# A change to a kernel

A Trainium2 kernel in raw Bass for eight cores. Each change is traced through the code before it is run; then its result is given, and at the end why.

## The inputs

From the reference program:

~~~python
kernel_name = 'mk_seq_postln_d1_jaxref_r8_9bd5e5'
_drawn_inputs = setup_inputs
def setup_inputs(seed: int=0):
    np.random.seed(seed)
    _w = jnp.asarray
    def _L0_attn_setup():
        import jax, jax.numpy as jnp
        import numpy as np
        B, S, E, H = (2, 256, 128, 16)
        D = E // H
        key = jax.random.key(seed)
        k1, k2, k3 = jax.random.split(key, 3)
        x = jax.random.normal(k1, (B, S, E), dtype=jnp.float32)
        lim_qkv = np.sqrt(6.0 / (E + 3 * E)).astype(np.float32)
        lim_out = np.sqrt(6.0 / (E + E)).astype(np.float32)
        w_qkv = jax.random.uniform(k2, (E, 3 * E), jnp.float32, -lim_qkv, lim_qkv)
        w_out = jax.random.uniform(k3, (E, E), jnp.float32, -lim_out, lim_out)
        return {'x': x, 'w_qkv': w_qkv, 'w_out': w_out}
    _L0_attn_in = _L0_attn_setup()
    def _L0_ffn_setup():
        import jax, jax.numpy as jnp
        import numpy as np
        E, H, I, K = (8, 128, 256, 2)
        B, S = (4, 256)
        key = jax.random.key(seed)
        k1, k2, k3, k4 = jax.random.split(key, 4)
        x = jax.random.normal(k1, (B, S, H), dtype=jnp.float32)
        router_w = jax.random.uniform(k2, (E, H), dtype=jnp.float32, minval=-1.0, maxval=1.0) / np.sqrt(H).astype(np.float32)
        w13 = jax.random.normal(k3, (E, H, 2 * I), dtype=jnp.float32) * 0.02
        w2 = jax.random.normal(k4, (E, I, H), dtype=jnp.float32) * 0.02
        return {'x': x, 'router_w': router_w, 'w13': w13, 'w2': w2}
    _L0_ffn_in = _L0_ffn_setup()
    _d = {'L0_attn_x': _L0_attn_in['x'], 'L0_attn_w_qkv': _L0_attn_in['w_qkv'], 'L0_attn_w_out': _L0_attn_in['w_out'], 'L0_ffn_router_w': _L0_ffn_in['router_w'], 'L0_ffn_w13': _L0_ffn_in['w13'], 'L0_ffn_w2': _L0_ffn_in['w2']}
    _x0 = _d['L0_attn_x']
    _d['L0_attn_x'] = jax.random.normal(jax.random.fold_in(jax.random.key(seed), 1), (4, 1024, 128), dtype=_x0.dtype)
    del _x0
    return _d
def setup_inputs(seed=0):
    import zlib
    import numpy as np
    out = dict(_drawn_inputs(seed))
    spreads = {}
    factors = {'L0_ffn_router_w': 8.0, 'L0_ffn_w13': 8.0, 'L0_ffn_w2': 8.0}
    for name, (base, spread) in spreads.items():
        noise = np.random.default_rng([zlib.crc32(name.encode()), seed]).standard_normal(out[name].shape)
        drawn = base * np.exp(spread * noise) if base else spread * noise
        out[name] = jnp.asarray(drawn.astype(out[name].dtype))
    for name, factor in factors.items():
        out[name] = (out[name] * factor).astype(out[name].dtype)
    return out
~~~

## The kernel

This version passes the check below. Parts that the changes do not touch are left out, as marked.

~~~python
from contextlib import ExitStack
import concourse.bass as bass
from concourse import mybir
F32 = mybir.dt.float32
BF16 = mybir.dt.bfloat16
F32R = mybir.dt.float32r
U32 = mybir.dt.uint32
ALU = mybir.AluOpType
ACT = mybir.ActivationFunctionType
AX_X = mybir.AxisListType.X
CORES = 8
P = 128
B, S, E = 4, 1024, 128
H, D = 16, 8
OWN = B * S // CORES
BANK = 512
GROUPS = 2
G = OWN // GROUPS
GT = G // P
KEY_TILES = S // P
PAIRS = H // 2
PGS = GROUPS * PAIRS
QH = 4
QUADS = GROUPS * H // QH
ENTRIES = QUADS * KEY_TILES
SCALE = float(D) ** -0.5
EPS = 1e-5
PARTS = 2
Q_PART = [0, 0, 1]
K_PART = [0, 1, 0]
TERMS = len(Q_PART)
STRIDE = TERMS + 1
SLOT = STRIDE * D
SLOTS = P // SLOT
DEPTH = H // SLOTS
ROW_GROUPS = [(0, 1), (1, 2), (2, 4)]
AHEAD = 13
UNITS = 2 * GT
LAG = 2
PBUF = 4
VCOLS = 32
NX, NI = 8, 256
TAKEN = 2
BLOCKS = NI // P
STEPS = GROUPS * NX
POOL_STEPS = STEPS - 2
DLAG = 4
HLAG = 2
HIN, HBUF = 3, 6
NORMS = 2 * GROUPS * GT
MINUS_ONES = -1.0058441162109375
def slot_of(pair):
    quad, odd = divmod(pair, 2)
    return 2 * (quad % 2), 2 * (quad // 2) + odd
def head_columns():
    head_at = {}
    for pair in range(PAIRS):
        slot, at = slot_of(pair)
        for head in range(2):
            head_at[slot + head, at] = 2 * pair + head
    return [head_at[slot, at] * D + d for half in range(0, DEPTH, 2) for slot in range(SLOTS) for d in range(D) for at in range(half, half + 2)]
def rows_of_heads():
    return [[float(row // SLOT), float(row % SLOT)] for row in range(P)]
def fill_order():
    fills = []
    for n in range(-AHEAD, ENTRIES):
        if n >= 0:
            fills.append(("scores", n))
        if n + AHEAD < ENTRIES:
            fills.append(("maxima", n + AHEAD))
    return fills
FILLS = fill_order()
FILL_OF = {fill: i for i, fill in enumerate(FILLS)}
BUFFERS = 3
def buffer_of(kind, n):
    return (FILL_OF[kind, n] + BUFFERS - 1) % BUFFERS
def fill_before(kind, n):
    i = FILL_OF[kind, n] - BUFFERS
    return FILLS[i] if i >= 0 else None
def turn_step(pg):
    return (pg + 1) * UNITS - AHEAD
def pair_turned_at(n):
    return [pg for pg in range(PGS) if turn_step(pg) == n]
def need(engine, semaphore, count):
    if count > 0:
        engine.wait_ge(semaphore, count)
def post_ln_block(nc, head_rows, xT, xres, w_qkv, w_out, router_t, w13, w2, out):
    share_scratch = nc.dram_tensor("share_scratch", (GROUPS, NX * GT, P), F32).ap()
    with ExitStack() as ctx:
        def sb(name, shape, dt=F32):
            return ctx.enter_context(nc.sbuf_tensor(name, shape, dt))
        def bank(name, columns=BANK):
            return ctx.enter_context(nc.psum_tensor(name, [P, columns], F32))
        def sem(name):
            return ctx.enter_context(nc.semaphore(name))
# ... lines 96 to 99 left out
        expert = sb("expert", [P, NX])
        wqkv_sb = sb("wqkv_sb", [P, 3 * E])
        wout_sb = sb("wout_sb", [P, E])
        router_sb = sb("router_sb", [P, NX])
        w13_hi = sb("w13_hi", [P, NX, 2 * NI], F32R)
        w13_lo = sb("w13_lo", [P, NX, 2 * NI], F32R)
        w2_hi = sb("w2_hi", [P, NX, BLOCKS, E], F32R)
        w2_lo = sb("w2_lo", [P, NX, BLOCKS, E], F32R)
        w13_in = sb("w13_in", [P, WBUF, 2 * NI])
        w2_in = sb("w2_in", [P, WBUF, BLOCKS, E])
        head_rows_sb = sb("head_rows_sb", [P, 2])
        QX = sb("QX", [P, DEPTH, OWN], F32R)
        KX = sb("KX", [P, DEPTH, S], F32R)
        VX = sb("VX", [P, KEY_TILES, H, VCOLS])
        probs = sb("probs", [P, PBUF, QH, G])
        maxima = sb("maxima", [P, 2, 2, 2, GT])
# ... lines 116 to 139 left out
        shares_sb = sb("shares_sb", [NX * GT, P])
        share_in = sb("share_in", [P, GROUPS, NX, G])
        out_sb = sb("out_sb", [P, GROUPS, GT, E])
        early = ExitStack()
        xT_sb = early.enter_context(nc.sbuf_tensor("xT_sb", [P, S], F32))
        q_parts = early.enter_context(nc.sbuf_tensor("q_parts", [P, PARTS, OWN], F32R))
        k_parts = early.enter_context(nc.sbuf_tensor("k_parts", [P, PARTS, S], F32R))
        early.close()
        silu_sb = sb("silu_sb", [P, 2, BLOCKS, G])
        hT = sb("hT", [P, HIN, BLOCKS, G])
        hT_hi = sb("hT_hi", [P, HBUF, BLOCKS, G], F32R)
        hT_lo = sb("hT_lo", [P, HBUF, BLOCKS, G], F32R)
        yT_sb = sb("yT_sb", [P, G])
        wide = [bank(f"wide{i}", 2 * BANK) for i in range(BUFFERS)]
        psO = bank("psO")
        psM = bank("psM")
        psB = wide[0:2]
        psY = [wide[2][:, g * BANK:g * BANK + G] for g in range(GROUPS)]
        y_turned_in = [psM, psO]
        wqkv_in, x_in = [sem(f"{name}_weights_in") for name in "qkv"], [sem(f"x_in{i}") for i in range(2)]
        head_rows_in = sem("head_rows_in")
        weights_in, xres_in = sem("weights_in"), sem("xres_in")
        experts_in = [sem(f"experts_in{e}") for e in range(NX)]
        w_high, w_split = sem("w_high"), sem("w_split")
        ident_step, ident_ready, ident_rounded = sem("ident_step"), sem("ident_ready"), sem("ident_rounded")
        constants_ready, vx_ready = sem("constants_ready"), sem("vx_ready")
        q_cleared, kx_cleared = sem("q_cleared"), sem("kx_cleared")
        projected, v_projected, v_kept = sem("projected"), sem("v_projected"), sem("v_kept")
        part_high, part_low = sem("part_high"), sem("part_low")
        k_rows_in, q_rows_in = ([sem(f"{name}_rows_in{i}") for i in range(len(ROW_GROUPS))] for name in "kq")
        keys_scored, max_done, row_max_ready = sem("keys_scored"), sem("max_done"), sem("row_max_ready")
        split_step, max_split, max_turned = sem("split_step"), sem("max_split"), sem("max_turned")
        shift_copied, shift_in = sem("shift_copied"), sem("shift_in")
        scores_ready, exp_done, pv_done = sem("scores_ready"), sem("exp_done"), sem("pv_done")
        out_copied, out_turned, normalized = sem("out_copied"), sem("out_turned"), sem("normalized")
        att_turned, attT_ready, proj_ready = sem("att_turned"), sem("attT_ready"), sem("proj_ready")
        residual_ready, var_ready, root_ready = sem("residual_ready"), sem("var_ready"), sem("root_ready")
        x1_ready, x1_turned = sem("x1_ready"), sem("x1_turned")
        x1T_ready, x1T_high, x1T_split = sem("x1T_ready"), sem("x1T_high"), sem("x1T_split")
        logits_ready, shifted_ready, ranked_ready, router_exp = sem("logits_ready"), sem("shifted_ready"), sem("ranked_ready"), sem("router_exp")
        gates_ready, shares_turned = sem("gates_ready"), sem("shares_turned")
        shares_copied, shares_stored = sem("shares_copied"), sem("shares_stored")
        shares_in = [sem(f"shares_in{g}") for g in range(GROUPS)]
        dve_step = sem("dve_step")
        gate_ready, up_ready, silu_done, up_used = sem("gate_ready"), sem("up_ready"), sem("silu_done"), sem("up_used")
        h_done, h_high, h_split, last_split = sem("h_done"), sem("h_high"), sem("h_split"), sem("last_split")
        y_ready, y_copied, y_turned = sem("y_ready"), sem("y_copied"), sem("y_turned")
        out_ready, out_stored = sem("out_ready"), sem("out_stored")
        SPLITS = [(k_parts[:, :, 0:BANK], wide[0][:, 0:BANK]), (k_parts[:, :, BANK:S], wide[0][:, BANK:2 * BANK]), (q_parts[:, :, :], psO[:, :])]
        K_SPLITS, ALL_SPLITS = 2, 3
        part_ready = [part_high, part_low]
        def lay_rows(engine, i, t, tile, parts, part, splits, laid):
            first, last = ROW_GROUPS[i]
            columns, pitch = parts.shape[2], parts.shape[1] * parts.shape[2]
            rows = tile[t:t + 1, first:first + 1, :].bitcast(F32)
            source = parts[first // 2 * (P // 2) + first % 2:, part, :].bitcast(F32)
            every = 2 // (last - first)
            engine.wait_ge(part_ready[part], splits)
            engine.dma_start(bass.AP(rows.tensor, rows.offset, [[STRIDE * DEPTH * columns, P // STRIDE], [columns, last - first], [1, columns]]),
                             bass.AP(source.tensor, source.offset, [[every * pitch, P // 2 // every], [1, columns]])).then_inc(laid[i], 16)
        def lay_q(engine, i, t):
            lay_rows(engine, i, t, QX, q_parts, Q_PART[t], ALL_SPLITS, q_rows_in)
        def lay_k(engine, i, t):
            lay_rows(engine, i, t, KX, k_parts, K_PART[t], K_SPLITS, k_rows_in)
        Q_TERMS = list(range(TERMS))
        K_TERMS = sorted(range(TERMS), key=lambda t: K_PART[t])
        block = ctx.enter_context(nc.Block())
        @block.sync
        def _(sp):
            sp.dma_start(wqkv_sb[:, E:2 * E], w_qkv[:, E:2 * E]).then_inc(wqkv_in[1], 16)
            sp.dma_start(xT_sb[:, 0:BANK], xT[:, 0:BANK]).then_inc(x_in[0], 16)
            sp.dma_start(wqkv_sb[:, 0:E], w_qkv[:, 0:E]).then_inc(wqkv_in[0], 16)
            sp.dma_start(xT_sb[:, BANK:S], xT[:, BANK:S]).then_inc(x_in[1], 16)
            sp.dma_start(wqkv_sb[:, 2 * E:3 * E], w_qkv[:, 2 * E:3 * E]).then_inc(wqkv_in[2], 16)
            sp.dma_start(head_rows_sb[:, :], head_rows).then_inc(head_rows_in, 16)
            def load_expert(e):
                sp.dma_start(w13_in[:, e % WBUF, :], w13[e]).then_inc(experts_in[e], 16)
                sp.dma_start(w2_in[:, e % WBUF, :, :], w2[e].rearrange("(k p) h -> p k h", p=P)).then_inc(experts_in[e], 16)
            for e in range(WBUF):
                load_expert(e)
            sp.wait_ge(kx_cleared, 1)
            sp.wait_ge(q_cleared, 1)
            for i in range(len(ROW_GROUPS)):
                for t in K_TERMS:
                    lay_k(sp, i, t)
                if i > 0:
                    for t in Q_TERMS:
                        lay_q(sp, i, t)
            sp.dma_start(wout_sb[:, :], w_out).then_inc(weights_in, 16)
            sp.dma_start(router_sb[:, :], router_t).then_inc(weights_in, 16)
            sp.dma_start(xres_sb[:, :, :, :], xres.rearrange("p (g t h) -> p g t h", g=GROUPS, t=GT)).then_inc(xres_in, 16)
            def load_shift(pg):
                g, pair = divmod(pg, PAIRS)
                slot, at = slot_of(pair)
                sp.wait_ge(shift_copied, pg + 1)
                for head in range(2):
                    row = (slot + head) * SLOT + TERMS
                    first = QX[row:row + 1, at:at + 1, g * G:(g + 1) * G].bitcast(F32)
                    sp.dma_start(bass.AP(first.tensor, first.offset, [[STRIDE * DEPTH * OWN, PARTS], [P, GT], [1, P]]),
                                 shift_sb[head * PARTS * GT:(head + 1) * PARTS * GT, :].bitcast(F32)).then_inc(shift_in, 16)
            def spread_shares(g):
                sp.wait_ge(shares_copied, g + 1)
                sp.dma_start(share_scratch[g], shares_sb[:, :]).then_inc(shares_stored, 16)
                sp.wait_ge(shares_stored, (g + 1) * 16)
                for first, last in ((0, 2), (2, NX)):
                    row = share_scratch[g:g + 1, first * GT:last * GT, :].rearrange("o r p -> o (r p)")
                    sp.dma_start(share_in[:, g, first:last, :].rearrange("p e t -> p (e t)"),
                                 row.to_broadcast([P, (last - first) * G])).then_inc(shares_in[g], 16)
            for pg in range(PGS):
                load_shift(pg)
                if pg < NX - WBUF:
                    e = WBUF + pg
                    sp.wait_ge(w_split, e - WBUF + 1)
                    load_expert(e)
            for g in range(GROUPS):
                spread_shares(g)
            for g in range(GROUPS):
                sp.wait_ge(out_ready, g + 1)
                sp.dma_start(out[:, g * GT * E:(g + 1) * GT * E].rearrange("p (t h) -> p t h", t=GT),
                             out_sb[:, g, :, :]).then_inc(out_stored, 16)
            sp.wait_ge(out_stored, GROUPS * 16)
        @block.gpsimd
        def _(pool):
            nc.gpsimd.memset(KX[:, :, :].rearrange("p a t -> p (a t)").bitcast(F32), -1.0).then_inc(kx_cleared, 1)
            nc.gpsimd.memset(ident[:, :], 0.0).then_inc(ident_step, 1)
            pool.wait_ge(ident_step, 1)
            nc.gpsimd.affine_select(out=ident[:, :], in_=ident[:, :], compare_op=ALU.not_equal, fill=1.0, base=0,
                                    pattern=[[-1, P]], channel_multiplier=1).then_inc(ident_step, 1)
            pool.wait_ge(ident_step, 2)
            nc.gpsimd.tensor_copy(ident_bf[:, :], ident[:, :]).then_inc(ident_ready, 1)
            nc.gpsimd.memset(VX[:, :, :, :], 0.0).then_inc(ident_step, 1)
            pool.wait_ge(ident_step, 3)
            nc.gpsimd.memset(VX[:, :, :, D:D + 1], 1.0).then_inc(vx_ready, 1)
            pool.wait_ge(q_cleared, 1)
            for t in Q_TERMS:
                lay_q(pool, 0, t)
            nc.gpsimd.memset(minus_half[:, :], -0.5)
            for e in range(NX):
                nc.gpsimd.memset(expert[:, e:e + 1], float(e))
            nc.gpsimd.memset(shares[:, :, :], 0.0).then_inc(constants_ready, 1)
            def low_weights(e):
                pool.wait_ge(w_high, e + 1)
                nc.gpsimd.tensor_tensor(w13_lo[:, e, :], w13_in[:, e % WBUF, :], w13_hi[:, e, :].bitcast(F32), ALU.subtract)
                nc.gpsimd.tensor_tensor(w2_lo[:, e, :, :], w2_in[:, e % WBUF, :, :], w2_hi[:, e, :, :].bitcast(F32),
                                        ALU.subtract).then_inc(w_split, 1)
            def split_max(pg):
                k = pg % 2
                pool.wait_ge(row_max_ready, pg + 1)
                need(pool, max_turned, pg - 1)
                nc.gpsimd.tensor_copy(max_parts[:, k, :, 0, :], row_max[:, k]).then_inc(split_step, 1)
                pool.wait_ge(split_step, pg + 1)
                nc.gpsimd.tensor_tensor(max_parts[:, k, :, 1, :], row_max[:, k], max_parts[:, k, :, 0, :].bitcast(F32), ALU.subtract).then_inc(max_split, 1)
            def root(n):
                pool.wait_ge(var_ready, n + 1)
                blocks = slice(n * GT, (n + 1) * GT)
                nc.gpsimd.tensor_tensor(var[:, 0, blocks], moment[:, blocks, 1], minus_half[:, blocks], ALU.pow).then_inc(root_ready, 1)
            def low_tokens(g):
                pool.wait_ge(x1T_high, g + 1)
                nc.gpsimd.tensor_tensor(x1T_lo[:, g, :], x1T_sb[:, :], x1T_hi[:, g, :].bitcast(F32), ALU.subtract).then_inc(x1T_split, 1)
            def low_hidden(f):
                pool.wait_ge(h_high, f + 1)
                nc.gpsimd.tensor_tensor(hT_lo[:, f % HBUF], hT[:, f % HIN], hT_hi[:, f % HBUF].bitcast(F32), ALU.subtract).then_inc(h_split, 1)
            for pg in range(PGS):
                split_max(pg)
                if pg == PGS - 2:
                    root(0)
                if pg < NX:
                    low_weights(pg)
            low_tokens(0)
            for f in range(POOL_STEPS):
                if f == 0:
                    root(1)
                if f == 1:
                    low_tokens(1)
                low_hidden(f)
            root(2)
            root(3)
        @block.tensor
        def _(pe):
            def project(i):
                half, which = ((0, 1), (1, 1), (0, 0))[i]
                pe.wait_ge(wqkv_in[which], 16)
                pe.wait_ge(x_in[half], 16)
                nc.tensor.matmul(SPLITS[i][1], wqkv_sb[:, which * E:(which + 1) * E], xT_sb[:, half * BANK:(half + 1) * BANK],
                                 start=True, stop=True).then_inc(projected, 1)
            for i in range(len(SPLITS)):
                project(i)
            pe.wait_ge(wqkv_in[2], 16)
            for u in range(KEY_TILES):
                nc.tensor.matmul(wide[1][:, u * P:(u + 1) * P], xT_sb[:, u * P:(u + 1) * P], wqkv_sb[:, 2 * E:3 * E],
                                 start=True, stop=True).then_inc(v_projected, 1)
            def buffer_free(kind, n):
                former = fill_before(kind, n)
                if former is not None:
                    pe.wait_ge(exp_done if former[0] == "scores" else max_done, former[1] + 1)
            def score_max(m):
                pg, v = divmod(m, UNITS)
                g, pair = divmod(pg, PAIRS)
                tile, half = divmod(v, 2)
                slot, at = slot_of(pair)
                for i, (first, last) in enumerate(ROW_GROUPS):
                    if (g, v) == (0, 0) and slot == 0 and at == first:
                        pe.wait_ge(k_rows_in[i], TERMS * 16)
                        pe.wait_ge(q_rows_in[i], TERMS * 16)
                if m == 1:
                    pe.wait_ge(part_low, 2)
                if m == 2:
                    pe.wait_ge(v_kept, 2)
                buffer_free("maxima", m)
                target = wide[buffer_of("maxima", m)]
                for head in range(2):
                    rows = slice((slot + head) * SLOT, (slot + head + 1) * SLOT)
                    token = g * G + tile * P
                    last = nc.tensor.matmul(target[:, head * BANK:(head + 1) * BANK], QX[rows, at, token:token + P],
                                            KX[rows, at, half * BANK:(half + 1) * BANK], start=True, stop=True)
                last.then_inc(keys_scored, 1)
            def score(n):
                quad, tile = divmod(n, KEY_TILES)
                g, quad = divmod(quad, QUADS // GROUPS)
                if tile == 0:
                    pe.wait_ge(shift_in, (n // KEY_TILES + 1) * QH * 16)
                buffer_free("scores", n)
                target = wide[buffer_of("scores", n)]
                for k in range(QH // 2):
                    slot, at = slot_of(quad * QH // 2 + k)
                    for head in range(2):
                        rows = slice((slot + head) * SLOT, (slot + head + 1) * SLOT)
                        last = nc.tensor.matmul(target[:, head * BANK + k * G:head * BANK + (k + 1) * G], KX[rows, at, tile * P:(tile + 1) * P],
                                                QX[rows, at, g * G:(g + 1) * G], start=True, stop=True)
                last.then_inc(scores_ready, 1)
            def times_v(n):
                i, tile = divmod(n, KEY_TILES)
                quad = i % (QUADS // GROUPS)
                pe.wait_ge(exp_done, n + 1)
                if tile == 0:
                    need(pe, out_copied, i)
                cols = slice(i % 2 * G, (i % 2 + 1) * G)
                for h in range(QH):
                    last = nc.tensor.matmul(psO[h * VCOLS:(h + 1) * VCOLS, cols], VX[:, tile, quad * QH + h, :], probs[:, n % PBUF, h % 2 * 2 + h // 2, :],
                                            start=(tile == 0), stop=(tile == KEY_TILES - 1))
                last.then_inc(pv_done, 1)
            misc_reader = []
            def take_misc(reader, count):
                if misc_reader:
                    pe.wait_ge(*misc_reader.pop())
                misc_reader.append((reader, count))
            def turn_max(pg):
                take_misc(shift_copied, pg + 1)
                pe.wait_ge(max_split, pg + 1)
                nc.tensor.transpose(psM[0:2 * PARTS * GT, 0:P],
                                    max_parts[:, pg % 2].rearrange("p h a t -> p (h a t)").bitcast(F32), ident[:, :]).then_inc(max_turned, 1)
            def turn_out(i):
                take_misc(normalized, i + 1)
                pe.wait_ge(out_copied, i + 1)
                for t in range(GT):
                    last = nc.tensor.transpose(psM[:, t * P:(t + 1) * P], oT_sb[:, t * P:(t + 1) * P], ident[:, :])
                last.then_inc(out_turned, 1)
            def turn_att(g):
                take_misc(attT_ready, g + 1)
                pe.wait_ge(normalized, (g + 1) * QUADS // GROUPS)
                for t in range(GT):
                    last = nc.tensor.transpose(psM[:, t * P:(t + 1) * P], att_sb[:, g, t, :], ident[:, :])
                last.then_inc(att_turned, 1)
            def project_out(g):
                take_misc(residual_ready, g + 1)
                if g == 0:
                    pe.wait_ge(weights_in, 2 * 16)
                for t in range(GT):
                    last = nc.tensor.matmul(psM[:, t * P:(t + 1) * P], attT_sb[:, t * P:(t + 1) * P], wout_sb[:, :], start=True, stop=True)
                last.then_inc(proj_ready, 1)
            def turn_x1(g):
                take_misc(x1T_ready, g + 1)
                pe.wait_ge(x1_ready, g + 1)
                for t in range(GT):
                    last = nc.tensor.transpose(psM[:, t * P:(t + 1) * P], x1_sb[:, t, :], ident[:, :])
                last.then_inc(x1_turned, 1)
            def route(g):
                take_misc(ranked_ready, g + 1)
                for t in range(GT):
                    last = nc.tensor.matmul(psM[:, t * NX:(t + 1) * NX], x1T_sb[:, t * P:(t + 1) * P], router_sb[:, :], start=True, stop=True)
                last.then_inc(logits_ready, 1)
            def turn_shares(g):
                take_misc(shares_copied, g + 1)
                pe.wait_ge(gates_ready, g + 1)
                nc.tensor.transpose(psM[:, 0:P], shares[:, :, :].rearrange("p e t -> p (e t)"), ident[:, :]).then_inc(shares_turned, 1)
            def turn_y(g):
                if g == 0:
                    take_misc(out_ready, 1)
                pe.wait_ge(y_copied, g + 1)
                for t in range(GT):
                    last = nc.tensor.transpose(y_turned_in[g][:, t * P:(t + 1) * P], yT_sb[:, t * P:(t + 1) * P], ident[:, :])
                last.then_inc(y_turned, 1)
            pe.wait_ge(part_low, 3)
            for n in range(-AHEAD, ENTRIES + LAG):
                if 0 <= n < ENTRIES:
                    score(n)
                if n + AHEAD < ENTRIES:
                    score_max(n + AHEAD)
                if n >= LAG:
                    times_v(n - LAG)
                for pg in pair_turned_at(n):
                    if pg == 0:
                        pe.wait_ge(ident_ready, 1)
                    turn_max(pg)
                if n > KEY_TILES and n % KEY_TILES == LAG + 3 and n < ENTRIES:
                    turn_out(n // KEY_TILES - 1)
                if n == MID + 4:
# ... lines 447 to 455 left out
            def three_passes(target, high, low, high_t, low_t):
                nc.tensor.matmul(target, high, high_t, start=True, stop=False)
                nc.tensor.matmul(target, high, low_t, start=False, stop=False)
                return nc.tensor.matmul(target, low, high_t, start=False, stop=True)
            def gate_or_up(f, which):
                g, e = divmod(f, NX)
                tokens = x1T_hi[:, g, :], x1T_lo[:, g, :]
                for blk in range(BLOCKS):
                    cols = slice(which * NI + blk * P, which * NI + (blk + 1) * P)
                    at = which * BANK + blk * G
                    last = three_passes(psB[f % 2][:, at:at + G], w13_hi[:, e, cols], w13_lo[:, e, cols], *tokens)
                return last
            def gate(f):
                if f % NX == 0:
                    pe.wait_ge(x1T_split, f // NX + 1)
                need(pe, silu_done, f - 1)
                gate_or_up(f, 0).then_inc(gate_ready, 1)
            def up(f):
                need(pe, up_used, f - 1)
                gate_or_up(f, 1).then_inc(up_ready, 1)
            def down(f):
                g, e = divmod(f, NX)
                y_bank = psY[g]
                if e == 0:
                    nc.tensor.matmul(y_bank, ident_r[:, :], x1T_hi[:, g, :], start=True, stop=False)
                    nc.tensor.matmul(y_bank, ident_r[:, :], x1T_lo[:, g, :], start=False, stop=False)
                pe.wait_ge(h_high, f + 1)
                for blk in range(BLOCKS):
                    for weights in (w2_hi, w2_lo):
                        nc.tensor.matmul(y_bank, weights[:, e, blk, :], hT_hi[:, f % HBUF, blk, :], start=False, stop=False)
                if f < POOL_STEPS:
                    pe.wait_ge(h_split, f + 1)
                else:
                    pe.wait_ge(last_split, f - POOL_STEPS + 1)
                for blk in range(BLOCKS):
                    last = nc.tensor.matmul(y_bank, w2_hi[:, e, blk, :], hT_lo[:, f % HBUF, blk, :], start=False,
                                            stop=(e == NX - 1 and blk == BLOCKS - 1))
                last.then_inc(y_ready, 1)
            pe.wait_ge(exp_done, ENTRIES)
            pe.wait_ge(w_split, NX)
            pe.wait_ge(max_done, ENTRIES)
            pe.wait_ge(ident_rounded, 1)
            for f in range(STEPS + DLAG):
                if f < STEPS:
                    gate(f)
                if f == 0:
# ... lines 502 to 520 left out
        def _(act):
            def high_part(i):
                parts, source = SPLITS[i]
                act.wait_ge(projected, i + 1)
                nc.scalar.copy(parts[:, 0, :], source).then_inc(part_high, 1)
            def keep_v(half):
                tiles = KEY_TILES // 2
                act.wait_ge(v_projected, (half + 1) * tiles)
                act.wait_ge(vx_ready, 1)
                nc.scalar.copy(VX[:, half * tiles:(half + 1) * tiles, :, 0:D],
                               wide[1][:, half * BANK:(half + 1) * BANK].rearrange("p (u h d) -> p u h d", u=tiles, d=D)).then_inc(v_kept, 1)
            def high_weights(e):
                act.wait_ge(experts_in[e], 2 * 16)
                nc.scalar.copy(w13_hi[:, e, :], w13_in[:, e % WBUF, :])
                nc.scalar.copy(w2_hi[:, e, :, :], w2_in[:, e % WBUF, :, :]).then_inc(w_high, 1)
            def exponentiate(n):
                act.wait_ge(scores_ready, n + 1)
                need(act, pv_done, n - PBUF + 1)
                nc.scalar.activation(probs[:, n % PBUF].rearrange("p h t -> p (h t)"), wide[buffer_of("scores", n)][:, :], ACT.Exp, scale=SCALE).then_inc(exp_done, 1)
            def copy_shift(pg):
                act.wait_ge(max_turned, pg + 1)
                need(act, shift_in, pg * 2 * 16)
                nc.scalar.copy(shift_sb[:, :], psM[0:2 * PARTS * GT, 0:P]).then_inc(shift_copied, 1)
            def copy_out(i):
                act.wait_ge(pv_done, (i + 1) * KEY_TILES)
                need(act, out_turned, i)
                nc.scalar.copy(oT_sb[:, :], psO[:, i % 2 * G:(i % 2 + 1) * G]).then_inc(out_copied, 1)
            def copy_attT(g):
                act.wait_ge(att_turned, g + 1)
                need(act, proj_ready, g)
                nc.scalar.copy(attT_sb[:, :], psM[:, 0:G]).then_inc(attT_ready, 1)
            def copy_x1T(g):
                act.wait_ge(x1_turned, g + 1)
                need(act, logits_ready, g)
                need(act, x1T_split, g)
                nc.scalar.copy(x1T_sb[:, :], psM[:, 0:G]).then_inc(x1T_ready, 1)
                act.wait_ge(x1T_ready, g + 1)
                nc.scalar.copy(x1T_hi[:, g, :], x1T_sb[:, :]).then_inc(x1T_high, 1)
            def router_exps(g):
                act.wait_ge(shifted_ready, g + 1)
                nc.scalar.activation(prob[:, :, :], prob[:, :, :], ACT.Exp).then_inc(router_exp, 1)
            def copy_shares(g):
                act.wait_ge(shares_turned, g + 1)
                need(act, shares_stored, g * 16)
                nc.scalar.copy(shares_sb[:, :], psM[0:NX * GT, 0:P]).then_inc(shares_copied, 1)
            for i in range(len(SPLITS)):
                high_part(i)
            for half in range(2):
                keep_v(half)
            act.wait_ge(ident_ready, 1)
            nc.scalar.copy(ident_r[:, :], ident[:, :]).then_inc(ident_rounded, 1)
            for e in range(4):
                high_weights(e)
            for n in range(-AHEAD, ENTRIES):
# ... lines 575 to 578 left out
                for pg in pair_turned_at(n):
                    copy_shift(pg)
                if n % 4 == 2 and n > 0 and 4 + n // 4 < NX:
                    high_weights(4 + n // 4)
                if n == MID + 4:
# ... lines 584 to 589 left out
                    copy_shares(0)
            copy_out(QUADS - 1)
            def silu(f):
                act.wait_ge(gate_ready, f + 1)
                need(act, h_done, f - 1)
                nc.scalar.activation(silu_sb[:, f % 2].rearrange("p b t -> p (b t)"), psB[f % 2][:, 0:BANK], ACT.Silu).then_inc(silu_done, 1)
            def high_hidden(f):
                act.wait_ge(h_done, f + 1)
                need(act, y_ready, f - HBUF + 1)
                nc.scalar.copy(hT_hi[:, f % HBUF], hT[:, f % HIN]).then_inc(h_high, 1)
            def copy_y(g):
                act.wait_ge(y_ready, (g + 1) * NX)
                need(act, y_turned, g)
                nc.scalar.copy(yT_sb[:, :], psY[g]).then_inc(y_copied, 1)
            for f in range(STEPS):
                silu(f)
                if f == 0:
                    copy_attT(1)
                if f == 3:
                    copy_x1T(1)
                if f == 6:
                    copy_shares(1)
                if HLAG <= f and f != 2:
                    high_hidden(f - HLAG)
                if f == 1:
                    high_hidden(0)
                if f == 4:
                    router_exps(1)
                if f == NX + 4:
                    copy_y(0)
            for f in range(STEPS - HLAG, STEPS):
                high_hidden(f)
            copy_y(1)
        @block.vector
        def _(dve):
            nc.vector.memset(QX[:, :, :].rearrange("p a t -> p (a t)").bitcast(F32), 0.0).then_inc(q_cleared, 1)
            def low_part(i):
                parts, source = SPLITS[i]
                dve.wait_ge(part_high, i + 1)
                nc.vector.tensor_tensor(parts[:, 1, :], source, parts[:, 0, :].bitcast(F32), ALU.subtract).then_inc(part_low, 1)
            for i in range(len(SPLITS)):
                low_part(i)
            def find_max(m):
                pg, v = divmod(m, UNITS)
                tile, half = divmod(v, 2)
                dve.wait_ge(keys_scored, m + 1)
                nc.vector.tensor_reduce(maxima[:, pg % 2, half, :, tile], wide[buffer_of("maxima", m)][:, :].rearrange("p (h k) -> p h k", h=2),
                                        AX_X, ALU.max).then_inc(max_done, 1)
            def join_max(pg):
                dve.wait_ge(max_done, (pg + 1) * UNITS)
                need(dve, max_split, pg - 1)
                nc.vector.tensor_tensor(row_max[:, pg % 2], maxima[:, pg % 2, 0], maxima[:, pg % 2, 1], ALU.max).then_inc(row_max_ready, 1)
            made = [0]
            def step(instruction):
                instruction.then_inc(dve_step, 1)
                made[0] += 1
            def settle():
                dve.wait_ge(dve_step, made[0])
            def link(instruction):
                step(instruction)
                settle()
            def normalize(i):
                g, quad = divmod(i, QUADS // GROUPS)
                turned = psM[:, 0:G].rearrange("p (t h c) -> p t h c", t=GT, c=VCOLS)
                dve.wait_ge(out_turned, i + 1)
                link(nc.vector.reciprocal(inv_sum[:, :, :], turned[:, :, :, D]))
                width = QH * D
                nc.vector.tensor_tensor(att_sb[:, g, :, quad * width:(quad + 1) * width].rearrange("p t (h d) -> p t h d", d=D),
                                        turned[:, :, :, 0:D], inv_sum[:, :, :].unsqueeze(3).to_broadcast([P, GT, QH, D]),
                                        ALU.mult).then_inc(normalized, 1)
            def statistics(n, src, t):
                step(nc.vector.bn_stats(stats[:, n * GT + t, :], src[:, t, :]))
            def moments(n):
                settle()
                for block in range(n * GT, (n + 1) * GT):
                    last = nc.vector.bn_aggr(moment[:, block, :], stats[:, block, :])
                step(last)
            def add_eps(n):
                settle()
                variances = moment[:, n * GT:(n + 1) * GT, 1]
                nc.vector.tensor_scalar(variances, variances, EPS, None, ALU.add).then_inc(var_ready, 1)
            def inverse_root(n):
                blocks = slice(n * GT, (n + 1) * GT)
                dve.wait_ge(root_ready, n + 1)
                inverse, factor = (var[:, m, blocks] for m in range(2))
                link(nc.vector.tensor_tensor(factor, inverse, inverse, ALU.mult))
                link(nc.vector.tensor_tensor(factor, factor, moment[:, blocks, 1], ALU.mult))
                link(nc.vector.tensor_scalar(factor, factor, -0.5, 1.5, ALU.mult, ALU.add))
                link(nc.vector.tensor_tensor(inverse, inverse, factor, ALU.mult))
            def residual(g):
                dve.wait_ge(proj_ready, g + 1)
                if g == 0:
                    dve.wait_ge(xres_in, 16)
                nc.vector.tensor_tensor(res_sb[:, :, :], psM[:, 0:G].rearrange("p (t h) -> p t h", t=GT), xres_sb[:, g], ALU.add).then_inc(residual_ready, 1)
            def residual_statistics(g, t):
                dve.wait_ge(residual_ready, g + 1)
                statistics(g, res_sb, t)
            def norm1(g):
                need(dve, x1_turned, g)
                for t in range(GT):
                    n = g * GT + t
                    last = nc.vector.tensor_scalar(x1_sb[:, t, :], res_sb[:, t, :], moment[:, n, 0:1], var[:, 0, n:n + 1],
                                                   ALU.subtract, ALU.mult)
                last.then_inc(x1_ready, 1)
            def rank_logits(g):
                dve.wait_ge(logits_ready, g + 1)
                for t in range(GT):
                    last = nc.vector.max(ranked[:, t, :], psM[:, t * NX:(t + 1) * NX])
                link(last)
                nc.vector.tensor_tensor(prob[:, :, :], ranked[:, :, :], ranked[:, :, 0:1].to_broadcast([P, GT, NX]),
                                        ALU.subtract).then_inc(shifted_ready, 1)
                for t in range(GT):
                    last = nc.vector.max_index(ranked_at[:, t, :], ranked[:, t, :], psM[:, t * NX:(t + 1) * NX])
                last.then_inc(ranked_ready, 1)
            def mark_taken(g):
                if g == 0:
                    dve.wait_ge(constants_ready, 1)
                dve.wait_ge(ranked_ready, g + 1)
                link(nc.vector.tensor_copy(taken_at[:, :, :], ranked_at[:, :, 0:TAKEN]))
                for t in range(GT):
                    last = nc.vector.tensor_tensor(taken[:, t], taken_at[:, t, :].unsqueeze(2).to_broadcast([P, TAKEN, NX]),
                                                   expert[:, :].unsqueeze(1).to_broadcast([P, TAKEN, NX]), ALU.is_equal)
                step(last)
            def share(g):
                dve.wait_ge(router_exp, g + 1)
                total, pair, inverse = (weight[:, k] for k in range(3))
                nc.vector.tensor_tensor(pair, prob[:, :, 0], prob[:, :, 1], ALU.add)
# ... lines 717 to 752 left out
            def up_times(f):
                dve.wait_ge(silu_done, f + 1)
                dve.wait_ge(up_ready, f + 1)
                silu = silu_sb[:, f % 2]
                nc.vector.tensor_tensor(silu, psB[f % 2][:, BANK:2 * BANK].rearrange("p (b t) -> p b t", b=BLOCKS), silu, ALU.mult).then_inc(up_used, 1)
            def share_times(f):
                g, e = divmod(f, NX)
                if e == 0:
                    dve.wait_ge(shares_in[g], 2 * 16)
                dve.wait_ge(up_used, f + 1)
                need(dve, h_split, f - HIN + 1)
                nc.vector.tensor_tensor(hT[:, f % HIN], silu_sb[:, f % 2], share_in[:, g, e, :].unsqueeze(1).to_broadcast([P, BLOCKS, G]),
                                        ALU.mult).then_inc(h_done, 1)
            def norm2(g):
                dve.wait_ge(y_turned, g + 1)
                sums = y_turned_in[g][:, 0:G].rearrange("p (t h) -> p t h", t=GT)
                for t in range(GT):
                    n = (GROUPS + g) * GT + t
                    last = nc.vector.tensor_scalar(out_sb[:, g, t, :], sums[:, t, :], moment[:, n, 0:1], var[:, 0, n:n + 1],
                                                   ALU.subtract, ALU.mult)
                last.then_inc(out_ready, 1)
            def statistics2(g):
                dve.wait_ge(y_turned, g + 1)
                for t in range(GT):
                    statistics(GROUPS + g, y_turned_in[g][:, 0:G].rearrange("p (t h) -> p t h", t=GT), t)
                moments(GROUPS + g)
                add_eps(GROUPS + g)
# ... lines 780 to 796 left out
                    for t in range(GT):
                        residual_statistics(1, t)
                    moments(1)
                    add_eps(1)
                if f == NX + 5:
                    statistics2(0)
            for f in range(POOL_STEPS, STEPS):
                dve.wait_ge(h_high, f + 1)
                nc.vector.tensor_tensor(hT_lo[:, f % HBUF], hT[:, f % HIN], hT_hi[:, f % HBUF].bitcast(F32), ALU.subtract).then_inc(last_split, 1)
            inverse_root(2)
            norm2(0)
            statistics2(1)
            inverse_root(3)
            norm2(1)
WBUF = 4
MID = ENTRIES // GROUPS + 4
def kernel(L0_attn_x, L0_attn_w_qkv, L0_attn_w_out, L0_ffn_router_w, L0_ffn_w13, L0_ffn_w2):
# ... lines 814 to 828 left out
    for core in range(CORES):
# ... lines 830 to 839 left out
    args = [nc.dram_tensor(n, in_maps[0][n].shape, mybir.dt.from_np(in_maps[0][n].dtype), kind="ExternalInput").ap() for n in names]
    out = nc.dram_tensor("out", (P, GROUPS * GT * E), F32, kind="ExternalOutput").ap()
# ... lines 842 to 846 left out
~~~

## The check

Each version is built for the chip and then run in the instruction-level simulator with its race detector on. The run must end, and the outputs must be finite and agree with the reference within bounds. A version can fail by a data race, a semaphore race, a deadlock, NaN or inf, wrong values, a read of memory that it has not written, or a refusal by the build. The simulator fills memory that was never written with NaN and refuses most reads of bytes that still belong to an earlier tile.

## Change 1, to the kernel above

~~~diff
--- before.py
+++ after.py
@@ -35,6 +35,8 @@
 DEPTH = H // SLOTS
 ROW_GROUPS = [(0, 1), (1, 2), (2, 4)]
 AHEAD = 13
+IDLE_FIRST, IDLE_STEP = 32, 6
+IDLE_COLS = 256
 UNITS = 2 * GT
 LAG = 2
 PBUF = 4
@@ -43,10 +45,8 @@
 TAKEN = 2
 BLOCKS = NI // P
 STEPS = GROUPS * NX
-POOL_STEPS = STEPS - 2
 DLAG = 4
-HLAG = 2
-HIN, HBUF = 3, 6
+HBUF = 6
 NORMS = 2 * GROUPS * GT
 MINUS_ONES = -1.0058441162109375
 def slot_of(pair):
@@ -103,10 +103,9 @@
         router_sb = sb("router_sb", [P, NX])
         w13_hi = sb("w13_hi", [P, NX, 2 * NI], F32R)
         w13_lo = sb("w13_lo", [P, NX, 2 * NI], F32R)
-        w2_hi = sb("w2_hi", [P, NX, BLOCKS, E], F32R)
-        w2_lo = sb("w2_lo", [P, NX, BLOCKS, E], F32R)
+        w2_sb = sb("w2_sb", [P, NX, BLOCKS, E])
         w13_in = sb("w13_in", [P, WBUF, 2 * NI])
-        w2_in = sb("w2_in", [P, WBUF, BLOCKS, E])
+        zero_sb = sb("zero_sb", [P, IDLE_COLS], BF16)
         head_rows_sb = sb("head_rows_sb", [P, 2])
         QX = sb("QX", [P, DEPTH, OWN], F32R)
         KX = sb("KX", [P, DEPTH, S], F32R)
@@ -146,9 +145,7 @@
         k_parts = early.enter_context(nc.sbuf_tensor("k_parts", [P, PARTS, S], F32R))
         early.close()
         silu_sb = sb("silu_sb", [P, 2, BLOCKS, G])
-        hT = sb("hT", [P, HIN, BLOCKS, G])
-        hT_hi = sb("hT_hi", [P, HBUF, BLOCKS, G], F32R)
-        hT_lo = sb("hT_lo", [P, HBUF, BLOCKS, G], F32R)
+        hT = sb("hT", [P, HBUF, BLOCKS, G])
         yT_sb = sb("yT_sb", [P, G])
         wide = [bank(f"wide{i}", 2 * BANK) for i in range(BUFFERS)]
         psO = bank("psO")
@@ -163,6 +160,7 @@
         w_high, w_split = sem("w_high"), sem("w_split")
         ident_step, ident_ready, ident_rounded = sem("ident_step"), sem("ident_ready"), sem("ident_rounded")
         constants_ready, vx_ready = sem("constants_ready"), sem("vx_ready")
+        zero_ready = sem("zero_ready")
         q_cleared, kx_cleared = sem("q_cleared"), sem("kx_cleared")
         projected, v_projected, v_kept = sem("projected"), sem("v_projected"), sem("v_kept")
         part_high, part_low = sem("part_high"), sem("part_low")
@@ -182,7 +180,7 @@
         shares_in = [sem(f"shares_in{g}") for g in range(GROUPS)]
         dve_step = sem("dve_step")
         gate_ready, up_ready, silu_done, up_used = sem("gate_ready"), sem("up_ready"), sem("silu_done"), sem("up_used")
-        h_done, h_high, h_split, last_split = sem("h_done"), sem("h_high"), sem("h_split"), sem("last_split")
+        h_done = sem("h_done")
         y_ready, y_copied, y_turned = sem("y_ready"), sem("y_copied"), sem("y_turned")
         out_ready, out_stored = sem("out_ready"), sem("out_stored")
         SPLITS = [(k_parts[:, :, 0:BANK], wide[0][:, 0:BANK]), (k_parts[:, :, BANK:S], wide[0][:, BANK:2 * BANK]), (q_parts[:, :, :], psO[:, :])]
@@ -214,7 +212,7 @@
             sp.dma_start(head_rows_sb[:, :], head_rows).then_inc(head_rows_in, 16)
             def load_expert(e):
                 sp.dma_start(w13_in[:, e % WBUF, :], w13[e]).then_inc(experts_in[e], 16)
-                sp.dma_start(w2_in[:, e % WBUF, :, :], w2[e].rearrange("(k p) h -> p k h", p=P)).then_inc(experts_in[e], 16)
+                sp.dma_start(w2_sb[:, e, :, :], w2[e].rearrange("(k p) h -> p k h", p=P)).then_inc(experts_in[e], 16)
             for e in range(WBUF):
                 load_expert(e)
             sp.wait_ge(kx_cleared, 1)
@@ -279,9 +277,7 @@
             nc.gpsimd.memset(shares[:, :, :], 0.0).then_inc(constants_ready, 1)
             def low_weights(e):
                 pool.wait_ge(w_high, e + 1)
-                nc.gpsimd.tensor_tensor(w13_lo[:, e, :], w13_in[:, e % WBUF, :], w13_hi[:, e, :].bitcast(F32), ALU.subtract)
-                nc.gpsimd.tensor_tensor(w2_lo[:, e, :, :], w2_in[:, e % WBUF, :, :], w2_hi[:, e, :, :].bitcast(F32),
-                                        ALU.subtract).then_inc(w_split, 1)
+                nc.gpsimd.tensor_tensor(w13_lo[:, e, :], w13_in[:, e % WBUF, :], w13_hi[:, e, :].bitcast(F32), ALU.subtract).then_inc(w_split, 1)
             def split_max(pg):
                 k = pg % 2
                 pool.wait_ge(row_max_ready, pg + 1)
@@ -296,9 +292,6 @@
             def low_tokens(g):
                 pool.wait_ge(x1T_high, g + 1)
                 nc.gpsimd.tensor_tensor(x1T_lo[:, g, :], x1T_sb[:, :], x1T_hi[:, g, :].bitcast(F32), ALU.subtract).then_inc(x1T_split, 1)
-            def low_hidden(f):
-                pool.wait_ge(h_high, f + 1)
-                nc.gpsimd.tensor_tensor(hT_lo[:, f % HBUF], hT[:, f % HIN], hT_hi[:, f % HBUF].bitcast(F32), ALU.subtract).then_inc(h_split, 1)
             for pg in range(PGS):
                 split_max(pg)
                 if pg == PGS - 2:
@@ -306,12 +299,8 @@
                 if pg < NX:
                     low_weights(pg)
             low_tokens(0)
-            for f in range(POOL_STEPS):
-                if f == 0:
-                    root(1)
-                if f == 1:
-                    low_tokens(1)
-                low_hidden(f)
+            root(1)
+            low_tokens(1)
             root(2)
             root(3)
         @block.tensor
@@ -328,6 +317,9 @@
             for u in range(KEY_TILES):
                 nc.tensor.matmul(wide[1][:, u * P:(u + 1) * P], xT_sb[:, u * P:(u + 1) * P], wqkv_sb[:, 2 * E:3 * E],
                                  start=True, stop=True).then_inc(v_projected, 1)
+            def idle_products(count):
+                for _ in range(count):
+                    nc.tensor.matmul(psO[:, 0:IDLE_COLS], zero_sb[:, 0:P], zero_sb[:, :], start=True, stop=True)
             def buffer_free(kind, n):
                 former = fill_before(kind, n)
                 if former is not None:
@@ -429,12 +421,16 @@
                 for t in range(GT):
                     last = nc.tensor.transpose(y_turned_in[g][:, t * P:(t + 1) * P], yT_sb[:, t * P:(t + 1) * P], ident[:, :])
                 last.then_inc(y_turned, 1)
+            pe.wait_ge(zero_ready, 1)
             pe.wait_ge(part_low, 3)
+            idle_products(IDLE_FIRST)
             for n in range(-AHEAD, ENTRIES + LAG):
                 if 0 <= n < ENTRIES:
                     score(n)
                 if n + AHEAD < ENTRIES:
                     score_max(n + AHEAD)
+                if n < 0:
+                    idle_products(IDLE_STEP)
                 if n >= LAG:
                     times_v(n - LAG)
                 for pg in pair_turned_at(n):
@@ -479,16 +475,9 @@
                 if e == 0:
                     nc.tensor.matmul(y_bank, ident_r[:, :], x1T_hi[:, g, :], start=True, stop=False)
                     nc.tensor.matmul(y_bank, ident_r[:, :], x1T_lo[:, g, :], start=False, stop=False)
-                pe.wait_ge(h_high, f + 1)
+                pe.wait_ge(h_done, f + 1)
                 for blk in range(BLOCKS):
-                    for weights in (w2_hi, w2_lo):
-                        nc.tensor.matmul(y_bank, weights[:, e, blk, :], hT_hi[:, f % HBUF, blk, :], start=False, stop=False)
-                if f < POOL_STEPS:
-                    pe.wait_ge(h_split, f + 1)
-                else:
-                    pe.wait_ge(last_split, f - POOL_STEPS + 1)
-                for blk in range(BLOCKS):
-                    last = nc.tensor.matmul(y_bank, w2_hi[:, e, blk, :], hT_lo[:, f % HBUF, blk, :], start=False,
+                    last = nc.tensor.matmul(y_bank, w2_sb[:, e, blk, :], hT[:, f % HBUF, blk, :], start=False,
                                             stop=(e == NX - 1 and blk == BLOCKS - 1))
                 last.then_inc(y_ready, 1)
             pe.wait_ge(exp_done, ENTRIES)
@@ -531,8 +520,7 @@
                                wide[1][:, half * BANK:(half + 1) * BANK].rearrange("p (u h d) -> p u h d", u=tiles, d=D)).then_inc(v_kept, 1)
             def high_weights(e):
                 act.wait_ge(experts_in[e], 2 * 16)
-                nc.scalar.copy(w13_hi[:, e, :], w13_in[:, e % WBUF, :])
-                nc.scalar.copy(w2_hi[:, e, :, :], w2_in[:, e % WBUF, :, :]).then_inc(w_high, 1)
+                nc.scalar.copy(w13_hi[:, e, :], w13_in[:, e % WBUF, :]).then_inc(w_high, 1)
             def exponentiate(n):
                 act.wait_ge(scores_ready, n + 1)
                 need(act, pv_done, n - PBUF + 1)
@@ -593,10 +581,6 @@
                 act.wait_ge(gate_ready, f + 1)
                 need(act, h_done, f - 1)
                 nc.scalar.activation(silu_sb[:, f % 2].rearrange("p b t -> p (b t)"), psB[f % 2][:, 0:BANK], ACT.Silu).then_inc(silu_done, 1)
-            def high_hidden(f):
-                act.wait_ge(h_done, f + 1)
-                need(act, y_ready, f - HBUF + 1)
-                nc.scalar.copy(hT_hi[:, f % HBUF], hT[:, f % HIN]).then_inc(h_high, 1)
             def copy_y(g):
                 act.wait_ge(y_ready, (g + 1) * NX)
                 need(act, y_turned, g)
@@ -609,20 +593,15 @@
                     copy_x1T(1)
                 if f == 6:
                     copy_shares(1)
-                if HLAG <= f and f != 2:
-                    high_hidden(f - HLAG)
-                if f == 1:
-                    high_hidden(0)
                 if f == 4:
                     router_exps(1)
                 if f == NX + 4:
                     copy_y(0)
-            for f in range(STEPS - HLAG, STEPS):
-                high_hidden(f)
             copy_y(1)
         @block.vector
         def _(dve):
             nc.vector.memset(QX[:, :, :].rearrange("p a t -> p (a t)").bitcast(F32), 0.0).then_inc(q_cleared, 1)
+            nc.vector.memset(zero_sb[:, :], 0.0).then_inc(zero_ready, 1)
             def low_part(i):
                 parts, source = SPLITS[i]
                 dve.wait_ge(part_high, i + 1)
@@ -760,8 +739,8 @@
                 if e == 0:
                     dve.wait_ge(shares_in[g], 2 * 16)
                 dve.wait_ge(up_used, f + 1)
-                need(dve, h_split, f - HIN + 1)
-                nc.vector.tensor_tensor(hT[:, f % HIN], silu_sb[:, f % 2], share_in[:, g, e, :].unsqueeze(1).to_broadcast([P, BLOCKS, G]),
+                need(dve, y_ready, f - HBUF + 1)
+                nc.vector.tensor_tensor(hT[:, f % HBUF], silu_sb[:, f % 2], share_in[:, g, e, :].unsqueeze(1).to_broadcast([P, BLOCKS, G]),
                                         ALU.mult).then_inc(h_done, 1)
             def norm2(g):
                 dve.wait_ge(y_turned, g + 1)
@@ -800,9 +779,6 @@
                     add_eps(1)
                 if f == NX + 5:
                     statistics2(0)
-            for f in range(POOL_STEPS, STEPS):
-                dve.wait_ge(h_high, f + 1)
-                nc.vector.tensor_tensor(hT_lo[:, f % HBUF], hT[:, f % HIN], hT_hi[:, f % HBUF].bitcast(F32), ALU.subtract).then_inc(last_split, 1)
             inverse_root(2)
             norm2(0)
             statistics2(1)
~~~

### Trace

1. The hunks, in order.
 - Constants: `IDLE_FIRST`, `IDLE_STEP`, `IDLE_COLS` arrive. `POOL_STEPS`, `HLAG`, `HIN` go, and `HBUF = 6` stays.
 - SBUF: `w2_hi`, `w2_lo`, `w2_in` become one F32 `w2_sb` over all experts. `zero_sb` (bf16, 256 columns) is new. `hT` gets 6 slots, and `hT_hi`/`hT_lo` go.
 - Semaphores: `zero_ready` is added; `h_high`, `h_split`, `last_split` go.
 - SP: expert w2 goes straight to `w2_sb[:, e]`.
 - Pool: `low_weights` splits only w13; `low_hidden` goes; the tail is `root(1)`, `low_tokens(1)`, `root(2)`, `root(3)`.
 - PE: `idle_products` writes `psO[:, 0:256]`; `down` multiplies F32 `w2_sb` by F32 `hT`.
 - ACT: w2 rounding and `high_hidden` go.
 - DVE: clears `zero_sb`; `share_times` uses `HBUF` slots and waits on `y_ready`; the last split loop goes.

2. Constants. Printed uses of the three deleted names all go with the removed blocks. The left-out lines (502 to 520, 780 to 796 and others) are not visible, so whether one uses a deleted name cannot be read there. The new names are defined at module level before use.

3. SBUF layout. w2 falls from 8192 + 8192 + 4096 bytes per partition to 8192, and `zero_sb` adds 512. The overlay is the delicate part. The early tiles are `xT_sb` 4096, `q_parts` 2·512·4 = 4096 and `k_parts` 2·1024·4 = 8192, together 16384 bytes. Allocated in their place are `silu_sb` 4096, `hT` 6·2·256·4 = 12288 (ending at 16384), and `yT_sb` 1024. If addresses are reused in that order, `hT` lies over `q_parts` and `k_parts`.
 Could `share_times` write `hT` while a row DMA still reads those parts? PE waits `k_rows_in[i]` and `q_rows_in[i]` at `TERMS * 16` when `slot == 0 and at == first`. `slot_of` gives pair 0 (0,0), pair 1 (0,1), pair 4 (0,2), so firsts 0, 1 and 2 are all met. Each semaphore's total is three DMAs of 16, so the full count is awaited. `gate` follows on PE, then `gate_ready`, silu, `silu_done`, and DVE's waits in `up_times`. The overlay is ordered. `silu_sb` over `xT_sb` has PE's earlier reads before the same gate.

4. `w2_sb`: who writes before PE reads? Two DMAs raise `experts_in[e]`, and ACT waits `2 * 16`, the total of both, so no partial count suffices. The remaining copy now carries `.then_inc(w_high, 1)`, Pool waits `w_high >= e + 1` and increments `w_split`, and PE does `pe.wait_ge(w_split, NX)` before any `down`. For e = 0 and e = 7 the chain is the same. No slot of `w2_sb` is reused. `w13_in` slot e % 4 is refilled after `w_split >= e - WBUF + 1`: at e = 4 that is 1, Pool's read of expert 0, itself after ACT's read. That closes both the write-after-read cases.

5. The new `down`. Both operands are F32, and the output is 256 fp32 columns in one bank, within 512. The group opens with `ident_r`/`x1T_hi` (both F32R, `start=True`) and continues with F32 products at `start=False`. Does mixing dtypes break accumulation? The Trainium skill ties accumulation to the written bits, which are set by any matmul write, and the sums are fp32 in PSUM. No other matmul starts in that bank between: gate and up go to `wide[0:2]`, while `psY[0]` and `psY[1]` are different banks of `wide[2]`. Stop comes at e = 7, blk = 1. Algebraically, w2·h replaces the high/low products, so the value is kept and a dropped low·low term returns.

6. The `hT` ring. DVE waits `need(dve, y_ready, f - HBUF + 1)`.
 - f = 0 to 5: count at most 0, no wait, slots 0 to 5 fresh.
 - f = 6: `y_ready >= 1`, so `down(0)`, the reader of slot 0, is done.
 - f = 15: `y_ready >= 10`, so `down(9)` is done, and 9 % 6 = 3 = 15 % 6.
 The increment is on the last matmul of `down`, and the skill says matmuls complete in program order. PE's read waits `h_done >= f + 1`, attached to DVE's write. At f = 0 that is 1, at f = 15 it is 16. Write and read are covered both ways.

7. Does that ring deadlock? PE's loop runs to `STEPS + DLAG`, which suggests `down` lags by 4; the call is left out. With that lag, `share_times(6)` needs `down(0)`, around PE step 4, which needs only `h_done >= 1`. `gate(f)` needs `silu_done >= f - 1`, and `silu(f)` needs `h_done >= f - 1`, so nothing there asks for a later `down`. The ring is wider than the lag, and no printed cycle appears.

8. ACT without `high_hidden`. The removed waits were on `h_done` and `y_ready`. Did they protect anything else? `silu_sb[f % 2]` is guarded by `need(act, h_done, f - 1)`: at f = 2, one, that is `share_times(0)`. `copy_y(0)` waits `y_ready >= 8`, and `copy_y(1)` waits 16 plus `y_turned >= 1`. Neither leaned on the removed block.

9. Pool's tail. `low_tokens(0)` waits `x1T_high >= 1`. `root(1)` waits `var_ready >= 2` from DVE's `add_eps(1)`; it previously also stood before `low_hidden(0)`, so it sits no earlier relative to `low_tokens(0)`. `low_tokens(1)` then feeds `x1T_split >= 2` for `gate(8)`. ACT's `copy_x1T(1)` at f = 3 needs `x1T_split >= 1`, already given. `root(2)` needs `add_eps(2)` from `statistics2(0)` at DVE f = 13. No cycle arises, since Pool no longer stands between hidden steps.

10. DVE's tail. `last_split` had PE as its only printed waiter, and that wait is gone. `inverse_root(2)` still waits `root_ready >= 3`.

11. Idle products. `zero_sb` is written whole by DVE's memset, with `zero_ready` attached, and PE waits it before the first product. Stationary is 128 by 128 bf16, moving 128 by 256 bf16, output 256 fp32 columns of PSUM: legal shapes. DVE's memset depends on nothing, so the wait ends.
 Is `psO` free? It held the q projection. ACT's `high_part(2)` and DVE's `low_part(2)` read it, and `low_part` waits `part_high`; PE waits `part_low >= 3`, so both readers are done. Products run first 32 times, then 6 after each n from -13 to -1, 78 in all. The first `times_v` is at n = 2, with `start=True` at tile 0. Its writes follow on the same in-order engine and overwrite the zeros. The half at 256 to 511 is begun by quad i = 1, also with `start=True`.
 Bank collision? `copy_out(0)` is the next reader, after `pv_done >= 8`. The skill warns of different row tiles sharing a bank, but idle products and `times_v` both contract all 128 partitions, while 32-row score matmuls write the `wide` banks. That closes it.

12. Weighing. No printed line gives a fault. The riskiest new access is DVE's overwrite of an `hT` slot that PE now reads directly, closed by `need(dve, y_ready, f - HBUF + 1)` and `pe.wait_ge(h_done, f + 1)`. The remaining doubt lies in the left-out loop lines. The forecast is a pass.

Verdict before the run: it passes the check (chance of passing: 90 in 100).

### Result

The version passed the check. It also gave the right result on a Trainium2 chip.

## Why change 1 passed

A near version failed with a data race:

~~~text
PsumBankConflict: PSUM bank conflict (core 0): Activation READ(psM) and the earlier PE WRITE(psM) both use PSUM bank 7, partitions 0-31, and nothing orders them: the earlier instruction is PE instruction #100 and engine Activation is only synchronized with PE instructions through #84.
Prior Instruction I-434 :  PE Matmult out=[dt.float32@psM_set+256:[[512, 128], [1, 256]]] in=[dt.bfloat16@zero_sb_set:[[256, 128], [1, 256]], dt.bfloat16@zero_sb_set:[[256, 128], [1, 128]]] start_tensor_calc=True stop_tensor_calc=True tile_size=(128, 128) tile_position=(0, 0) 
[cut]
~~~

From that version to this one:

~~~diff
--- before.py
+++ after.py
@@ -320,5 +320,5 @@
             def idle_products(count):
                 for _ in range(count):
-                    nc.tensor.matmul(psM[:, BANK - IDLE_COLS:BANK], zero_sb[:, 0:P], zero_sb[:, :], start=True, stop=True)
+                    nc.tensor.matmul(psO[:, 0:IDLE_COLS], zero_sb[:, 0:P], zero_sb[:, :], start=True, stop=True)
             def buffer_free(kind, n):
                 former = fill_before(kind, n)
@@ -423,6 +423,6 @@
                 last.then_inc(y_turned, 1)
             pe.wait_ge(zero_ready, 1)
+            pe.wait_ge(part_low, 3)
             idle_products(IDLE_FIRST)
-            pe.wait_ge(part_low, 3)
             for n in range(-AHEAD, ENTRIES + LAG):
                 if 0 <= n < ENTRIES:
~~~

The easiest place to break is the scratch bank of the idle products, because they run between PE work that other engines read. Here they write `psO[:, 0:IDLE_COLS]`. Its earlier readers, ACT's `high_part(2)` and DVE's `low_part(2)`, are finished by `pe.wait_ge(part_low, 3)`, which stands before `idle_products(IDLE_FIRST)`. Its next reader, `copy_out(0)`, waits `pv_done` of 8, raised by later matmuls of the same in-order engine.

The near version wrote `psM[:, BANK - IDLE_COLS:BANK]`. `turn_step(0)` is 4 - 13 = -9, so `turn_max(0)` fills psM there and ACT's `copy_shift(0)` reads it, waiting only `max_turned`. Idle products at n = -8 and -7 follow with no wait on ACT.

The message names an ACT read of psM and PE #100, with ACT synchronized through #84. Counting from 1, without waits: 3 + 8 + 32, then 5 steps of 8, plus the transpose is 84; two more steps of 8 end at 100, an idle product. The message does not name the ACT instruction; of the printed ACT reads of psM, `copy_shift(0)` is the one that waits for that transpose.

Columns 256 to 511 are disjoint from the 128 that ACT reads, yet the bank and quadrant are shared. The Trainium skill states that rule, and the message applies it. With psO and `part_low` waited only after the first products, the q reads would be unordered; that pairing was not run.

The trace in hindsight. Step 11 decided the new risk: it named the earlier psO readers, the `part_low >= 3` wait, and `copy_out(0)` behind `pv_done >= 8`. Its 78 is 13 steps of 6 and leaves out the first 32; the idle products are 110 in all. Steps 4 and 6 closed the changed weight and `hT` chains, with 15 % 6 = 9 % 6 = 3 correct.

Step 12 ranked the `hT` slot as riskiest; the near run shows that the idle products' bank was the nearer failure. Step 7 rested on the unseen call of `down`, and step 2 left deleted names in unseen lines open; the pass settles both for this build.

To carry over. When filler matmuls are added to keep the PE busy, list every engine that reads the chosen PSUM bank while they run, by bank and quadrant rather than by column, and find the wait that finishes each reader before the next filler.
